# A change to a kernel

A Trainium2 kernel in Tile. Each change is traced through the code before it is run; then its result is given, and at the end why.

## The inputs

From the reference program:

~~~python
kernel_name = 'mk_xattn_ffn_d1_seqx_r4_11aa29'
~~~

The reference program's inputs, by name, type and shape:

~~~text
x: float32 [8, 512, 256]
ctx_2048: float32 [8, 512, 512]
mask_BxS2_fk1: float32 [8, 512]
L0_xattn_W_src: float32 [512, 512]
L0_xattn_b_src: float32 [512]
L0_xattn_W_tgt: float32 [256, 256]
L0_xattn_b_tgt: float32 [256]
L0_xattn_W_out: float32 [256, 512]
L0_xattn_b_out: float32 [256]
L0_ffn_gate_w: float32 [16, 256]
L0_ffn_w_gate: float32 [16, 256, 128]
L0_ffn_w_up: float32 [16, 256, 128]
L0_ffn_w_down: float32 [16, 128, 256]
L0_ffn_sw_gate: float32 [256, 128]
L0_ffn_sw_up: float32 [256, 128]
L0_ffn_sw_down: float32 [128, 256]
~~~

## The kernel

This version passes the check below.

~~~python
import math
from contextlib import ExitStack
import concourse.bass as bass
import concourse.tile as tile
from concourse import mybir
from concourse.masks import make_identity
from concourse._compat import with_exitstack
F32 = mybir.dt.float32
F32R = mybir.dt.float32r
F16 = mybir.dt.float16
BF16 = mybir.dt.bfloat16
I32 = mybir.dt.int32
AF = mybir.ActivationFunctionType
ALU = mybir.AluOpType
AX = mybir.AxisListType
PSUM = bass.MemoryType.PSUM
DRAM = bass.MemoryType.DRAM
@with_exitstack
def kernel_body(
    ctx: ExitStack,
    tc: tile.TileContext,
    x: bass.AP,
    cx: bass.AP,
    mask: bass.AP,
    W_src: bass.AP,
    b_src: bass.AP,
    W_tgt: bass.AP,
    b_tgt: bass.AP,
    W_out: bass.AP,
    b_out: bass.AP,
    gate_w: bass.AP,
    w_gate: bass.AP,
    w_up: bass.AP,
    w_down: bass.AP,
    sw_gate: bass.AP,
    sw_up: bass.AP,
    sw_down: bass.AP,
    out: bass.AP,
):
    nc = tc.nc
    P = 128
    B, S, D = x.shape
    CS = cx.shape[2]
    NH = 8
    HD = D // NH
    NT = S // P
    KC = CS // P
    E, _, H = w_gate.shape
    NE = E + 1
    TOPK = 8
    SCALE = 1.0 / math.sqrt(HD)
    LSH = 10.0 * math.log(2.0)
    NEG = -1.0e30
    EPS = 1e-5
    NSLOT = 8
    VW = 97
    WN = 1536
    FB = 1
    const = ctx.enter_context(tc.tile_pool(name="const", bufs=1))
    dram = ctx.enter_context(tc.tile_pool(name="dram", bufs=2, space=DRAM))
    small = ctx.enter_context(tc.tile_pool(name="small", bufs=2))
    ident = const.tile([P, P], F32, name="ident")
    make_identity(nc, ident)
    lsh = const.tile([P, 1], F32, name="lsh")
    nc.vector.memset(lsh, LSH)
    def rsqrt(dst, src, n, parts=P):
        half = small.tile([P, 8], F32, tag="rs_h", name="rs_h")[:parts, :n]
        tmp = small.tile([P, 8], F32, tag="rs_t", name="rs_t")[:parts, :n]
        itm = small.tile([P, 8], I32, tag="rs_i", name="rs_i")[:parts, :n]
        nc.vector.tensor_scalar(half, src, -0.5, None, ALU.mult)
        nc.vector.tensor_scalar(itm, src.bitcast(I32), 1, None, ALU.logical_shift_right)
        nc.vector.tensor_scalar(dst.bitcast(I32), itm, -1, 0x5F3759DF, ALU.mult, ALU.add)
        for _ in range(3):
            nc.vector.tensor_tensor(tmp, dst, dst, ALU.mult)
            nc.vector.tensor_tensor(tmp, tmp, half, ALU.mult)
            nc.vector.scalar_tensor_tensor(dst, tmp, 1.5, dst, ALU.add, ALU.mult)
    def ln_stats(xb):
        st = small.tile([P, NT, 6], F32, tag="ln_st", name="ln_st")
        mv = small.tile([P, NT, 2], F32, tag="ln_mv", name="ln_mv")
        ve = small.tile([P, NT], F32, tag="ln_ve", name="ln_ve")
        rs = small.tile([P, NT], F32, tag="ln_rs", name="ln_rs")
        for c in range(NT):
            nc.vector.bn_stats(st[:, c, :], xb[:, c, :])
            nc.vector.bn_aggr(mv[:, c, :], st[:, c, :])
        nc.vector.tensor_scalar(ve, mv[:, :, 1], EPS, None, ALU.add)
        rsqrt(rs, ve, NT)
        return mv, rs
    def split(hi, lo, src, hi_eng="act", lo_eng="dve"):
        if hi_eng == "act":
            nc.scalar.copy(hi, src)
        elif hi_eng == "dve":
            nc.vector.tensor_copy(hi, src)
        else:
            nc.gpsimd.tensor_scalar(hi, src, 1.0, None, ALU.mult)
        eng = nc.vector if lo_eng == "dve" else nc.gpsimd
        eng.tensor_tensor(lo, src, hi.bitcast(F32), ALU.subtract)
    def mm3(ps, lh, ll, rh, rl, start, stop):
        nc.tensor.matmul(ps, ll, rh, start=start, stop=False)
        nc.tensor.matmul(ps, lh, rl, start=False, stop=False)
        nc.tensor.matmul(ps, lh, rh, start=False, stop=stop)
    gwh = const.tile([P, 2, E], F32R, name="gwh")
    gwl = const.tile([P, 2, E], F32R, name="gwl")
    wpool = ctx.enter_context(tc.tile_pool(name="wpool", bufs=1))
    ap = ctx.enter_context(tc.tile_pool(name="ap", bufs=1))
    psS = ctx.enter_context(tc.tile_pool(name="psS", bufs=2, space=PSUM))
    pso = ctx.enter_context(tc.tile_pool(name="pso", bufs=1, space=PSUM))
    psm = ctx.enter_context(tc.tile_pool(name="psm", bufs=1, space=PSUM))
    psy = ctx.enter_context(tc.tile_pool(name="psy", bufs=1, space=PSUM))
    psg = ctx.enter_context(tc.tile_pool(name="psgu", bufs=1, space=PSUM))
    def misc(name):
        return psm.tile([P, 512], F32, tag="misc", name=name)
    def row(name, dt=F32, parts=P):
        return ap.tile([P, S], dt, tag="row", name=name, bufs=4)[:parts, :]
    def stage(name):
        return ap.tile([P, S], F32R, tag="stage", name=name, bufs=4)
    def n4(name):
        return ap.tile([P, NT, D], F32, tag="n4", name=name, bufs=2)
    xt = {}
    cxt = {}
    def load_x(b):
        xt[b] = ap.tile([P, NT, D], F32, tag="x", name=f"x{b}", bufs=3)
        nc.sync.dma_start(xt[b], x[b].rearrange("(c p) d -> p c d", p=P))
    def load_ctx(b):
        t = []
        for g in range(2):
            th = ap.tile([P, 2, CS], F32, tag="cx", name=f"cx{b}{g}", bufs=2)
            nc.sync.dma_start(th, cx[b, g * 256 : (g + 1) * 256, :].rearrange("(c p) f -> p c f", p=P))
            t += [th[:, 0, :], th[:, 1, :]]
        cxt[b] = t
    wsh = wpool.tile([P, KC, 2 * D], F32R, name="wsh")
    wsl = wpool.tile([P, KC, 2 * D], F32R, name="wsl")
    wth = wpool.tile([P, 2, D], F32R, name="wth")
    wtl = wpool.tile([P, 2, D], F32R, name="wtl")
    woh = wpool.tile([P, 4, D], F32R, name="woh")
    wol = wpool.tile([P, 4, D], F32R, name="wol")
    bkc = wpool.tile([P, 2], F32, name="bkc")
    bvc = wpool.tile([P, 2], F32, name="bvc")
    bqc = wpool.tile([P, 2], F32, name="bqc")
    bob = wpool.tile([P, D], F32, name="bob")
    mrow = dram.tile([B, S], F32, name="mrow", bufs=1)
    wdr = dram.tile([NE, P, WN], F32, name="wdr", bufs=1)
    load_x(0)
    load_ctx(0)
    wt_n = ap.tile([P, 2, D], F32, tag="x", name="wt_n", bufs=3)
    nc.sync.dma_start(wt_n, W_tgt.rearrange("(c p) f -> p c f", p=P))
    ws_n = []
    for g in range(2):
        t = n4(f"ws_n{g}").rearrange("p c d -> p (c d)").rearrange("p (c f) -> p c f", c=2)
        nc.sync.dma_start(t, W_src[g * 256 : (g + 1) * 256, :].rearrange("(c p) f -> p c f", p=P))
        ws_n += [t[:, 0, :], t[:, 1, :]]
    wo_n = ap.tile([P, 2, 2 * D], F32, tag="x", name="wo_n", bufs=3)
    nc.sync.dma_start(wo_n, W_out.rearrange("(c p) f -> p c f", p=P))
    with nc.allow_non_contiguous_dma("bias columns"):
        nc.sync.dma_start(bkc, b_src[0:D].rearrange("(c p) -> p c", p=P))
        nc.sync.dma_start(bvc, b_src[D : 2 * D].rearrange("(c p) -> p c", p=P))
        nc.sync.dma_start(bqc, b_tgt.rearrange("(c p) -> p c", p=P))
    nc.sync.dma_start(bob, b_out.unsqueeze(0).to_broadcast([P, D]))
    m8 = row("m8", parts=B)
    nc.sync.dma_start(m8, mask)
    nc.vector.tensor_scalar(m8, m8, 0.0, NEG, ALU.is_equal, ALU.mult)
    nc.sync.dma_start(mrow, m8)
    gw_n = row("gw_n", parts=E)[:, :D]
    nc.sync.dma_start(gw_n, gate_w)
    kst = [ap.tile([99, S], F32R, name=f"kst{i}") for i in range(NSLOT)]
    qst = [ap.tile([99, S], F32R, name=f"qst{i}") for i in range(NSLOT)]
    for i in range(NSLOT):
        nc.gpsimd.memset(kst[i][96:99, :].bitcast(F32), 1.0)
        nc.gpsimd.memset(qst[i][96:99, :].bitcast(F32), 1.0)
    v3s = [ap.tile([P, NT, NH, VW], BF16, name=f"v3_{i}") for i in range(2)]
    for i in range(2):
        nc.gpsimd.memset(v3s[i][:, :, :, HD : HD + 1], 1.0)
    def transposed(name, ins, n):
        ps = misc(name)
        for i, a in enumerate(ins):
            nc.tensor.transpose(ps[:, i * P : (i + 1) * P], a, ident)
        return ps[:, :n]
    for ic in range(2):
        ps = transposed(f"wtT{ic}", [wt_n[:, oc, ic * P : (ic + 1) * P] for oc in range(2)], D)
        split(wth[:, ic, :], wtl[:, ic, :], ps)
    for ic in range(KC):
        ps = transposed(f"wsT{ic}", [ws_n[oc][:, ic * P : (ic + 1) * P] for oc in range(4)], 2 * D)
        split(wsh[:, ic, :], wsl[:, ic, :], ps)
    for ic in range(4):
        ps = transposed(f"woT{ic}", [wo_n[:, oc, ic * P : (ic + 1) * P] for oc in range(2)], D)
        split(woh[:, ic, :], wol[:, ic, :], ps)
    onesf = row("onesf")[:, :P]
    nc.vector.memset(onesf, 1.0)
    bvf = row("bvf")[:, :D]
    bvh = stage("bvh")[:, :D]
    bvl = stage("bvl")[:, :D]
    for c in range(2):
        nc.vector.tensor_scalar(bvf[:, c * P : (c + 1) * P], onesf, bvc[:, c : c + 1], None, ALU.mult)
    split(bvh, bvl, bvf)
    psb = misc("psb")
    for c in range(2):
        mm3(psb[:, :D], bvh[:, c * P : (c + 1) * P], bvl[:, c * P : (c + 1) * P], woh[:, 2 + c, :], wol[:, 2 + c, :], c == 0, c == 1)
    nc.vector.tensor_tensor(bob, psb[:, :D], bob, ALU.add)
    gsq = row("gsq", parts=E)[:, :D]
    gss = small.tile([E, 1], F32, name="gss")
    grs = small.tile([E, 1], F32, name="grs")
    nc.vector.tensor_tensor(gsq, gw_n, gw_n, ALU.mult)
    nc.vector.tensor_reduce(gss, gsq, AX.X, ALU.add)
    nc.vector.tensor_scalar(gss, gss, 1e-24, None, ALU.max)
    rsqrt(grs, gss, 1, E)
    nc.vector.tensor_scalar(gw_n, gw_n, grs, None, ALU.mult)
    psgw = misc("psgw")
    for c in range(2):
        nc.tensor.transpose(psgw[:, c * E : (c + 1) * E], gw_n[:, c * P : (c + 1) * P], ident[:E, :E])
    split(gwh.rearrange("p c e -> p (c e)"), gwl.rearrange("p c e -> p (c e)"), psgw[:, : 2 * E])
    def prep_w(e):
        sg, su, sd = (w_gate[e], w_up[e], w_down[e]) if e < E else (sw_gate, sw_up, sw_down)
        raw = row(f"raw{e}")
        r4 = raw.rearrange("p (k j h) -> p k j h", k=2, j=2)
        rawd = row(f"rawd{e}")[:, :D]
        nc.sync.dma_start(r4[:, :, 0, :], sg.rearrange("(k p) h -> p k h", p=P))
        nc.sync.dma_start(r4[:, :, 1, :], su.rearrange("(k p) h -> p k h", p=P))
        nc.sync.dma_start(rawd, sd)
        w = wtile(f"wp{e}")
        split(w[:, 0:512], w[:, 512:1024], raw)
        split(w[:, 1024:1280], w[:, 1280:1536], rawd)
        nc.sync.dma_start(wdr[e], w.bitcast(F32))
    def wtile(name):
        return ap.tile([P, WN], F32R, tag="w", name=name, bufs=3)
    st = {}
    def prep_x(b):
        xb = xt[b]
        mv, rs = ln_stats(xb)
        xn = n4(f"xn{b}")
        for c in range(NT):
            nc.vector.tensor_scalar(xn[:, c, :], xb[:, c, :], mv[:, c, 0:1], rs[:, c : c + 1], ALU.subtract, ALU.mult)
        xh = ap.tile([P, 2, S], F32R, tag="xh", name=f"xh{b}")
        xl = ap.tile([P, 2, S], F32R, tag="xl", name=f"xl{b}")
        for k in range(2):
            ps = transposed(f"xT{b}{k}", [xn[:, c, k * P : (k + 1) * P] for c in range(NT)], S)
            split(xh[:, k, :], xl[:, k, :], ps)
        for c in range(NT):
            nc.gpsimd.tensor_tensor(xb[:, c, :], xb[:, c, :], bob, ALU.add)
        st[b] = {"xh": xh, "xl": xl}
    def prep_ctx(b):
        t = cxt[b]
        ch = ap.tile([P, KC, S], F32R, tag="ch", name=f"ch{b}")
        cl = ap.tile([P, KC, S], F32R, tag="cl", name=f"cl{b}")
        for c in range(NT):
            ps = transposed(f"cT{b}{c}", [t[c][:, k * P : (k + 1) * P] for k in range(KC)], S)
            p3 = ps.rearrange("p (k s) -> p k s", k=KC)
            split(ch[:, :, c * P : (c + 1) * P], cl[:, :, c * P : (c + 1) * P], p3)
        st[b]["ch"], st[b]["cl"] = ch, cl
    def slot(b, h):
        return (b * NH + h) % NSLOT
    def proj_q(b, m):
        s = st[b]
        mb = row(f"mb{b}{m}")
        nc.sync.dma_start(mb, mask[b : b + 1, :].to_broadcast([P, S]))
        ps = misc(f"q{b}{m}")
        for k in range(2):
            mm3(ps, wth[:, k, m * P : (m + 1) * P], wtl[:, k, m * P : (m + 1) * P], s["xh"][:, k, :], s["xl"][:, k, :], k == 0, k == 1)
        nc.vector.scalar_tensor_tensor(mb, ps, bqc[:, m : m + 1], mb, ALU.add, ALU.mult)
        qh = stage(f"qh{b}{m}")
        ql = stage(f"ql{b}{m}")
        split(qh, ql, mb, "act", "pool")
        for j in range(4):
            sl = slot(b, 4 * m + j)
            r = slice(j * HD, (j + 1) * HD)
            nc.sync.dma_start(qst[sl][0:32, :].bitcast(F32), qh[r, :].bitcast(F32))
            nc.sync.dma_start(qst[sl][32:64, :].bitcast(F32), qh[r, :].bitcast(F32))
            nc.sync.dma_start(qst[sl][64:96, :].bitcast(F32), ql[r, :].bitcast(F32))
    def proj_k(b, m):
        s = st[b]
        ps = misc(f"k{b}{m}")
        for k in range(KC):
            mm3(ps, wsh[:, k, m * P : (m + 1) * P], wsl[:, k, m * P : (m + 1) * P], s["ch"][:, k, :], s["cl"][:, k, :], k == 0, k == KC - 1)
        kh = stage(f"kh{b}{m}")
        kl = stage(f"kl{b}{m}")
        nc.scalar.activation(kh, ps, AF.Identity, bias=bkc[:, m : m + 1])
        nc.vector.scalar_tensor_tensor(kl, ps, bkc[:, m : m + 1], kh.bitcast(F32), ALU.add, ALU.subtract)
        for j in range(4):
            sl = slot(b, 4 * m + j)
            r = slice(j * HD, (j + 1) * HD)
            nc.sync.dma_start(kst[sl][0:32, :].bitcast(F32), kh[r, :].bitcast(F32))
            nc.sync.dma_start(kst[sl][32:64, :].bitcast(F32), kl[r, :].bitcast(F32))
            nc.sync.dma_start(kst[sl][64:96, :].bitcast(F32), kh[r, :].bitcast(F32))
            nc.sync.dma_start(kst[sl][96:97, :].bitcast(F32), mrow[b : b + 1, :])
    def proj_v(b, g):
        s = st[b]
        ps = misc(f"v{b}{g}")
        for i in range(2):
            c = 2 * g + i
            for k in range(KC):
                mm3(ps[:, i * D : (i + 1) * D], s["ch"][:, k, c * P : (c + 1) * P], s["cl"][:, k, c * P : (c + 1) * P], wsh[:, k, D : 2 * D], wsl[:, k, D : 2 * D], k == 0, k == KC - 1)
        v3 = v3s[b % 2]
        pv = ps.rearrange("p (i h d) -> p i h d", i=2, h=NH)
        cs = slice(2 * g, 2 * g + 2)
        b1 = v3[:, cs, :, 0:HD]
        b2 = v3[:, cs, :, HD + 1 : 2 * HD + 1]
        b3 = v3[:, cs, :, 2 * HD + 1 : 3 * HD + 1]
        r1 = row(f"vr{b}{g}").rearrange("p (i h d) -> p i h d", i=2, h=NH)
        nc.scalar.copy(b1, pv)
        nc.vector.tensor_tensor(r1, pv, b1, ALU.subtract)
        nc.vector.tensor_copy(b2, r1)
        nc.gpsimd.tensor_tensor(b3, r1, b2, ALU.subtract)
    def out_proj(b, nm, lh, ll, wk):
        xb = xt[b]
        for g in range(2):
            ps = misc(f"{nm}{b}{g}")
            for i in range(2):
                c = 2 * g + i
                for k in range(2):
                    mm3(ps[:, i * D : (i + 1) * D], lh[k][:, c * P : (c + 1) * P], ll[k][:, c * P : (c + 1) * P], woh[:, wk + k, :], wol[:, wk + k, :], k == 0, k == 1)
            xg = xb[:, 2 * g : 2 * g + 2, :].rearrange("p c d -> p (c d)")
            nc.vector.tensor_tensor(xg, ps, xg, ALU.add)
    def xpart(b):
        s = st[b]
        out_proj(b, "xo", [s["xh"][:, k, :] for k in range(2)], [s["xl"][:, k, :] for k in range(2)], 0)
    def scores_max(b, h):
        sl = slot(b, h)
        if h % 4 == 0:
            st[b][f"nm{h // 4}"] = small.tile([P, NT, 4], F32, tag="nm", name=f"nm{b}{h}")
        nm = st[b][f"nm{h // 4}"]
        for c in range(NT):
            ps = psS.tile([P, S], F32, tag="s", name=f"s1_{b}{h}{c}")
            nc.tensor.matmul(ps, qst[sl][0:97, c * P : (c + 1) * P], kst[sl][0:97, :], start=True, stop=True)
            nc.vector.tensor_reduce(nm[:, c, h % 4 : h % 4 + 1], ps, AX.X, ALU.max, negate=True)
    def max_rows(b, g):
        nm = st[b][f"nm{g}"]
        mx = small.tile([P, NT, 4, 2], F32R, tag="mx", name=f"mx{b}{g}")
        nc.vector.tensor_copy(mx[:, :, :, 0], nm)
        nc.vector.tensor_tensor(mx[:, :, :, 1], nm, mx[:, :, :, 0].bitcast(F32), ALU.subtract)
        ps = misc(f"mT{b}{g}")
        for c in range(NT):
            nc.tensor.transpose(ps[:8, c * P : (c + 1) * P], mx[:, c].rearrange("p h j -> p (h j)").bitcast(F32), ident)
        mt = row(f"mt{b}{g}", F32, 8)
        nc.scalar.copy(mt.bitcast(F32R), ps[:8, :])
        for j in range(4):
            nc.sync.dma_start(qst[slot(b, 4 * g + j)][97:99, :].bitcast(F32), mt[2 * j : 2 * j + 2, :])
    def probs(b, h):
        sl = slot(b, h)
        P4 = []
        for c in range(NT):
            ps = psS.tile([P, S], F32, tag="s", name=f"s2_{b}{h}{c}")
            nc.tensor.matmul(ps, kst[sl][0:99, c * P : (c + 1) * P], qst[sl][0:99, :], start=True, stop=True)
            p32 = row(f"p32_{b}{h}{c}")
            ph = ap.tile([P, S], F16, tag="ph", name=f"ph_{b}{h}{c}", bufs=6)
            pl = ap.tile([P, S], F16, tag="pl", name=f"pl_{b}{h}{c}", bufs=6)
            nc.scalar.activation(p32, ps, AF.Exp, bias=lsh, scale=SCALE)
            nc.scalar.activation(ph, ps, AF.Exp, bias=lsh, scale=SCALE)
            nc.gpsimd.tensor_tensor(pl, p32, ph, ALU.subtract)
            P4.append((ph, pl))
        return P4
    def attend(b, h, P4):
        s = st[b]
        v3 = v3s[b % 2]
        if h == 0:
            s["on"] = n4(f"on{b}")
        on = s["on"]
        po = pso.tile([P, NT, P], F32, tag="o", name=f"o{b}{h}")
        for k, (ph, pl) in enumerate(P4):
            for c in range(NT):
                nc.tensor.matmul(po[:, c, 0:VW], ph[:, c * P : (c + 1) * P], v3[:, k, h, :], start=(k == 0 and c == 0), stop=False, skip_group_check=True)
                nc.tensor.matmul(po[:, c, 0 : 2 * HD + 1], pl[:, c * P : (c + 1) * P], v3[:, k, h, 0 : 2 * HD + 1], start=False, stop=(k == NT - 1), skip_group_check=True)
        oc = ap.tile([P, NT, VW], F32, tag="oc", name=f"oc{b}{h}", bufs=2)
        nc.scalar.copy(oc, po[:, :, 0:VW])
        r = small.tile([P, NT, 1], F32, tag="orc", name=f"orc{b}{h}")
        nc.vector.reciprocal(r, oc[:, :, HD : HD + 1])
        t = ap.tile([P, NT, HD], F32, tag="ot", name=f"ot{b}{h}", bufs=2)
        nc.vector.tensor_tensor(t, oc[:, :, HD + 1 : 2 * HD + 1], oc[:, :, 2 * HD + 1 : VW], ALU.add)
        nc.vector.tensor_tensor(t, t, oc[:, :, 0:HD], ALU.add)
        nc.vector.tensor_tensor(on[:, :, h * HD : (h + 1) * HD], t, r.to_broadcast([P, NT, HD]), ALU.mult)
    def finish(b):
        on = st[b]["on"]
        oh, ol = [], []
        for k in range(2):
            ps = transposed(f"oT{b}{k}", [on[:, c, k * P : (k + 1) * P] for c in range(NT)], S)
            oh.append(stage(f"oh{b}{k}"))
            ol.append(stage(f"ol{b}{k}"))
            split(oh[k], ol[k], ps)
        out_proj(b, "oo", oh, ol, 2)
    fs = {}
    def ffn_prep(b):
        xb = xt[b]
        mv, rs = ln_stats(xb)
        xf = n4(f"xf{b}")
        for c in range(NT):
            nc.vector.tensor_scalar(xf[:, c, :], xb[:, c, :], mv[:, c, 0:1], rs[:, c : c + 1], ALU.subtract, ALU.mult)
        fh = ap.tile([P, 2, S], F32R, tag="fh", name=f"fh{b}", bufs=FB)
        fl = ap.tile([P, 2, S], F32R, tag="fl", name=f"fl{b}", bufs=FB)
        for k in range(2):
            ps = transposed(f"fT{b}{k}", [xf[:, c, k * P : (k + 1) * P] for c in range(NT)], S)
            split(fh[:, k, :], fl[:, k, :], ps)
        ss = small.tile([P, NT], F32, tag="ss", name=f"ss{b}")
        rn = small.tile([P, NT], F32, tag="rn", name=f"rn{b}")
        nc.vector.tensor_tensor(ss, rs, rs, ALU.mult)
        nc.vector.scalar_tensor_tensor(ss, ss, float(D), mv[:, :, 1], ALU.mult, ALU.mult)
        nc.vector.tensor_scalar(ss, ss, 1e-24, None, ALU.max)
        rsqrt(rn, ss, NT)
        lg = misc(f"lg{b}")[:, : NT * E].rearrange("p (c e) -> p c e", c=NT)
        for c in range(NT):
            for k in range(2):
                mm3(lg[:, c, :], fh[:, k, c * P : (c + 1) * P], fl[:, k, c * P : (c + 1) * P], gwh[:, k, :], gwl[:, k, :], k == 0, k == 1)
        sc = small.tile([P, NT, E], F32, tag="sc", name=f"sc{b}")
        nc.vector.tensor_tensor(sc, lg, rn.unsqueeze(2).to_broadcast([P, NT, E]), ALU.mult)
        nc.scalar.activation(sc, sc, AF.Tanh, scale=0.5)
        nc.vector.tensor_scalar(sc, sc, 0.5, 0.5, ALU.mult, ALU.add)
        t8 = small.tile([P, NT, TOPK], F32, tag="t8", name=f"t8{b}")
        rep = small.tile([P, NT, E], F32, tag="rep", name=f"rep{b}")
        for c in range(NT):
            nc.vector.max(t8[:, c, :], sc[:, c, :])
            nc.vector.match_replace(rep[:, c, :], t8[:, c, :], sc[:, c, :], 0.0)
        sm = small.tile([P, NT], F32, tag="sm", name=f"sm{b}")
        nc.vector.tensor_reduce(sm, t8, AX.X, ALU.add)
        nc.vector.tensor_scalar(sm, sm, 2.0, None, ALU.mult)
        nc.vector.reciprocal(sm, sm)
        nc.vector.tensor_tensor(sc, sc, rep, ALU.subtract)
        nc.vector.tensor_tensor(sc, sc, sm.unsqueeze(2).to_broadcast([P, NT, E]), ALU.mult)
        pc = misc(f"gT{b}")
        for c in range(NT):
            nc.tensor.transpose(pc[:E, c * P : (c + 1) * P], sc[:, c, :], ident)
        ct = row(f"ct{b}", parts=E)
        nc.scalar.copy(ct, pc[:E, :])
        cd = dram.tile([E, S], F32, tag="cd", name=f"cd{b}")
        nc.sync.dma_start(cd, ct)
        fs[b] = [fh, fl, cd, None, None]
    def up(b, e):
        fh, fl, cd = fs[b][:3]
        w = wtile(f"w{b}_{e}")
        nc.sync.dma_start(w.bitcast(F32), wdr[e])
        if e < E:
            cb = ap.tile([P, S], F32, tag="cb", name=f"cb{b}_{e}", bufs=3)
            nc.sync.dma_start(cb, cd[e : e + 1, :].to_broadcast([P, S]))
        g = psg.tile([P, S], F32, tag="g", name=f"g{b}_{e}")
        u = psg.tile([P, S], F32, tag="u", name=f"u{b}_{e}")
        for j, ps in ((0, g), (1, u)):
            for k in range(2):
                o = (2 * k + j) * H
                mm3(ps, w[:, o : o + H], w[:, 512 + o : 512 + o + H], fh[:, k, :], fl[:, k, :], k == 0, k == 1)
        a = ap.tile([P, S], F32, tag="act", name=f"act{b}_{e}", bufs=3)
        nc.scalar.activation(a, g, AF.Tanh, scale=0.5)
        nc.vector.scalar_tensor_tensor(a, a, 1.0, g, ALU.add, ALU.mult)
        if e < E:
            nc.gpsimd.tensor_tensor(a, a, cb, ALU.mult)
            nc.vector.tensor_tensor(a, u, a, ALU.mult)
        else:
            nc.vector.scalar_tensor_tensor(a, a, 0.5, u, ALU.mult, ALU.mult)
        hh = ap.tile([P, S], F32R, tag="hh", name=f"hh{b}_{e}", bufs=2)
        hl = ap.tile([P, S], F32R, tag="hl", name=f"hl{b}_{e}", bufs=2)
        split(hh, hl, a, "act", "dve")
        return w, hh, hl
    def down(b, e, w, hh, hl):
        y = fs[b][3]
        for c in range(NT):
            cs = slice(c * P, (c + 1) * P)
            o = y[:, c, :]
            nc.tensor.matmul(o, hl[:, cs], w[:, 1024:1280], start=(e == 0 and c % 2 == 0), stop=False, skip_group_check=True)
            nc.tensor.matmul(o, hh[:, cs], w[:, 1280:1536], start=False, stop=False, skip_group_check=True)
            nc.tensor.matmul(o, hh[:, cs], w[:, 1024:1280], start=False, stop=(e == NE - 1), skip_group_check=True)
    def expert(b, e):
        f = fs[b]
        if e == 0:
            f[3] = psy.tile([P, NT, D], F32, tag="y", name=f"y{b}")
        cur = (b, e, *up(b, e))
        if f[4] is not None:
            down(*f[4])
        f[4] = cur
        if e == NE - 1:
            down(*cur)
            xb = xt[b]
            for c in range(0, NT, 2):
                nc.vector.tensor_tensor(xb[:, c : c + 2, :], f[3][:, c : c + 2, :], xb[:, c : c + 2, :], ALU.add)
            nc.sync.dma_start(out[b].rearrange("(c p) d -> p c d", p=P), xb)
    units = [(b, e) for b in range(B) for e in range(NE)]
    done = [0]
    def experts(n, last):
        for _ in range(n):
            if done[0] < len(units) and units[done[0]][0] <= last:
                expert(*units[done[0]])
                done[0] += 1
    prep_x(0)
    prep_ctx(0)
    proj_q(0, 0)
    proj_k(0, 0)
    proj_v(0, 0)
    proj_v(0, 1)
    load_x(1)
    load_ctx(1)
    xpart(0)
    for h in range(4):
        scores_max(0, h)
    max_rows(0, 0)
    pend = None
    we = 0
    for b in range(B):
        nb = b + 1 < B
        for h in range(NH):
            if h == 0:
                proj_q(b, 1)
                proj_k(b, 1)
            cur = (b, h, probs(b, h))
            if pend is not None:
                attend(*pend)
            pend = cur
            if h == 0:
                if b > 0:
                    finish(b - 1)
                    if b > 1:
                        experts(NE, b - 2)
                    ffn_prep(b - 1)
            elif h == 1:
                scores_max(b, 4)
                scores_max(b, 5)
            elif h == 2:
                scores_max(b, 6)
                scores_max(b, 7)
                max_rows(b, 1)
            if nb:
                if h == 2:
                    st[b + 1] = {}
                    prep_x(b + 1)
                elif h == 3:
                    prep_ctx(b + 1)
                    if b + 2 < B:
                        load_x(b + 2)
                        load_ctx(b + 2)
                elif h == 4:
                    proj_q(b + 1, 0)
                    proj_k(b + 1, 0)
                elif h == 5:
                    proj_v(b + 1, 0)
                    scores_max(b + 1, 0)
                    scores_max(b + 1, 1)
                elif h == 6:
                    scores_max(b + 1, 2)
                    scores_max(b + 1, 3)
                    max_rows(b + 1, 0)
                    proj_v(b + 1, 1)
                elif h == 7:
                    xpart(b + 1)
            if b == 0:
                for _ in range(3 if h == 0 else 2):
                    if we < NE:
                        prep_w(we)
                        we += 1
            else:
                experts(3 if h == 1 else 2, b - 1)
    attend(*pend)
    finish(B - 1)
    experts(NE, B - 2)
    ffn_prep(B - 1)
    experts(NE, B - 1)
_INS = ['x', 'ctx_2048', 'mask_BxS2_fk1', 'L0_xattn_W_src', 'L0_xattn_b_src', 'L0_xattn_W_tgt', 'L0_xattn_b_tgt', 'L0_xattn_W_out', 'L0_xattn_b_out', 'L0_ffn_gate_w', 'L0_ffn_w_gate', 'L0_ffn_w_up', 'L0_ffn_w_down', 'L0_ffn_sw_gate', 'L0_ffn_sw_up', 'L0_ffn_sw_down']
_OUTS = [((8, 512, 256), 'float32')]
def kernel(**inputs):
    import numpy as _np
    import concourse.bacc as _bacc
    import concourse.tile as _tile
    from concourse import mybir as _mybir
    from concourse.bass_utils import run_bass_kernel_spmd as _run
    nc = _bacc.Bacc("TRN2", target_bir_lowering=False, num_devices=1)
    arrays, args = {}, []
    for name in _INS:
        a = _np.ascontiguousarray(inputs[name])
        if a.dtype.kind in "iu":
            a = a.astype(_np.int64)
        arrays[f"in_{name}_dram"] = a
        args.append(nc.dram_tensor(f"in_{name}_dram", a.shape, _mybir.dt.from_np(a.dtype), kind="ExternalInput").ap())
    for i, (shape, dtype) in enumerate(_OUTS):
        dt = _mybir.dt.from_np(_np.dtype(dtype))
        args.append(nc.dram_tensor(f"out_{i}_dram", shape, dt, kind="ExternalOutput").ap())
    with _tile.TileContext(nc) as tc:
        kernel_body(tc, *args)
    r = _run(nc, [arrays], core_ids=[0])
    got = tuple(r.results[0][f"out_{i}_dram"] for i in range(len(_OUTS)))
    return got[0]
~~~

## The check

Each version is built for the chip and then run in the instruction-level simulator with its race detector on. The run must end, and the outputs must be finite and agree with the reference within bounds. A version can fail by a data race, a semaphore race, a deadlock, NaN or inf, wrong values, a read of memory that it has not written, or a refusal by the build. The simulator fills memory that was never written with NaN and refuses most reads of bytes that still belong to an earlier tile. Tile gives a tile its slot at its first write; tiles of one tag take their slots in the order in which the code first writes them, while other ready work may be reordered; a deadlock over slots is found when the kernel is built. The race detector takes semaphore waits and drains, with what follows from them, as order. Queue order serves between TensorE's matmuls and transposes, except in the row-tile case below; on another engine it does not order a compute instruction's write after an earlier compute instruction's read, whatever the distance. It also counts as data races, when nothing orders them, two engines on one PSUM bank and 32-partition quadrant, reads included; two matmuls from different row tiles of one tiling mode into one bank and quadrant; and two Pool instructions in which different Q7 cores both read or both write the same 16 partitions, the cores being counted from each operand's start partition. A wait on an engine's compute instruction covers its earlier compute instructions. Most reads of SBUF or PSUM bytes last written under another tensor's name are refused, padding included.

## Change 1, to the kernel above

~~~diff
--- before.py
+++ after.py
@@ -52,10 +52,9 @@
     LSH = 10.0 * math.log(2.0)
     NEG = -1.0e30
     EPS = 1e-5
-    NSLOT = 8
     VW = 97
     WN = 1536
-    FB = 1
+    FB = 2
     const = ctx.enter_context(tc.tile_pool(name="const", bufs=1))
     dram = ctx.enter_context(tc.tile_pool(name="dram", bufs=2, space=DRAM))
     small = ctx.enter_context(tc.tile_pool(name="small", bufs=2))
@@ -102,15 +101,13 @@
     gwl = const.tile([P, 2, E], F32R, name="gwl")
     wpool = ctx.enter_context(tc.tile_pool(name="wpool", bufs=1))
     ap = ctx.enter_context(tc.tile_pool(name="ap", bufs=1))
-    psS = ctx.enter_context(tc.tile_pool(name="psS", bufs=2, space=PSUM))
-    pso = ctx.enter_context(tc.tile_pool(name="pso", bufs=1, space=PSUM))
-    psm = ctx.enter_context(tc.tile_pool(name="psm", bufs=1, space=PSUM))
+    psm = ctx.enter_context(tc.tile_pool(name="psm", bufs=4, space=PSUM))
     psy = ctx.enter_context(tc.tile_pool(name="psy", bufs=1, space=PSUM))
     psg = ctx.enter_context(tc.tile_pool(name="psgu", bufs=1, space=PSUM))
     def misc(name):
         return psm.tile([P, 512], F32, tag="misc", name=name)
     def row(name, dt=F32, parts=P):
-        return ap.tile([P, S], dt, tag="row", name=name, bufs=4)[:parts, :]
+        return ap.tile([P, S], dt, tag="row", name=name, bufs=2)[:parts, :]
     def stage(name):
         return ap.tile([P, S], F32R, tag="stage", name=name, bufs=4)
     def n4(name):
@@ -122,10 +119,10 @@
         nc.sync.dma_start(xt[b], x[b].rearrange("(c p) d -> p c d", p=P))
     def load_ctx(b):
         t = []
-        for g in range(2):
-            th = ap.tile([P, 2, CS], F32, tag="cx", name=f"cx{b}{g}", bufs=2)
-            nc.sync.dma_start(th, cx[b, g * 256 : (g + 1) * 256, :].rearrange("(c p) f -> p c f", p=P))
-            t += [th[:, 0, :], th[:, 1, :]]
+        for c in range(NT):
+            th = ap.tile([P, CS], F32, tag="cx", name=f"cx{b}{c}", bufs=2)
+            nc.sync.dma_start(th, cx[b, c * P : (c + 1) * P, :])
+            t.append(th)
         cxt[b] = t
     wsh = wpool.tile([P, KC, 2 * D], F32R, name="wsh")
     wsl = wpool.tile([P, KC, 2 * D], F32R, name="wsl")
@@ -137,7 +134,8 @@
     bvc = wpool.tile([P, 2], F32, name="bvc")
     bqc = wpool.tile([P, 2], F32, name="bqc")
     bob = wpool.tile([P, D], F32, name="bob")
-    mrow = dram.tile([B, S], F32, name="mrow", bufs=1)
+    kscr = dram.tile([2 * B, 67, 4, S], F32, name="kscr", bufs=1)
+    qscr = dram.tile([2 * B, 65, 4, S], F32, name="qscr", bufs=1)
     wdr = dram.tile([NE, P, WN], F32, name="wdr", bufs=1)
     load_x(0)
     load_ctx(0)
@@ -158,17 +156,16 @@
     m8 = row("m8", parts=B)
     nc.sync.dma_start(m8, mask)
     nc.vector.tensor_scalar(m8, m8, 0.0, NEG, ALU.is_equal, ALU.mult)
-    nc.sync.dma_start(mrow, m8)
+    o16 = row("o16", parts=16)
+    nc.gpsimd.memset(o16, 1.0)
+    for g in range(2):
+        nc.sync.dma_start(kscr[:, 64].rearrange("(b g) j s -> b g j s", g=2)[:, g], m8.unsqueeze(1).to_broadcast([B, 4, S]))
+    nc.sync.dma_start(kscr[:, 65:67].rearrange("n r j s -> n (r j) s"), o16.unsqueeze(1).to_broadcast([16, 8, S]))
+    nc.sync.dma_start(qscr[:, 64], o16.unsqueeze(1).to_broadcast([16, 4, S]))
     gw_n = row("gw_n", parts=E)[:, :D]
     nc.sync.dma_start(gw_n, gate_w)
-    kst = [ap.tile([99, S], F32R, name=f"kst{i}") for i in range(NSLOT)]
-    qst = [ap.tile([99, S], F32R, name=f"qst{i}") for i in range(NSLOT)]
-    for i in range(NSLOT):
-        nc.gpsimd.memset(kst[i][96:99, :].bitcast(F32), 1.0)
-        nc.gpsimd.memset(qst[i][96:99, :].bitcast(F32), 1.0)
-    v3s = [ap.tile([P, NT, NH, VW], BF16, name=f"v3_{i}") for i in range(2)]
-    for i in range(2):
-        nc.gpsimd.memset(v3s[i][:, :, :, HD : HD + 1], 1.0)
+    v3 = ap.tile([P, NT, NH, VW], BF16, name="v3")
+    nc.gpsimd.memset(v3[:, :, :, HD : HD + 1], 1.0)
     def transposed(name, ins, n):
         ps = misc(name)
         for i, a in enumerate(ins):
@@ -245,8 +242,9 @@
             p3 = ps.rearrange("p (k s) -> p k s", k=KC)
             split(ch[:, :, c * P : (c + 1) * P], cl[:, :, c * P : (c + 1) * P], p3)
         st[b]["ch"], st[b]["cl"] = ch, cl
-    def slot(b, h):
-        return (b * NH + h) % NSLOT
+    def stack(b, h):
+        q, k = st[b][f"stk{h // 4}"]
+        return q[:, h % 4, :], k[:, h % 4, :]
     def proj_q(b, m):
         s = st[b]
         mb = row(f"mb{b}{m}")
@@ -258,12 +256,13 @@
         qh = stage(f"qh{b}{m}")
         ql = stage(f"ql{b}{m}")
         split(qh, ql, mb, "act", "pool")
-        for j in range(4):
-            sl = slot(b, 4 * m + j)
-            r = slice(j * HD, (j + 1) * HD)
-            nc.sync.dma_start(qst[sl][0:32, :].bitcast(F32), qh[r, :].bitcast(F32))
-            nc.sync.dma_start(qst[sl][32:64, :].bitcast(F32), qh[r, :].bitcast(F32))
-            nc.sync.dma_start(qst[sl][64:96, :].bitcast(F32), ql[r, :].bitcast(F32))
+        n = 2 * b + m
+        nc.sync.dma_start(qscr[n, 0:32].rearrange("r j s -> j r s"), qh.bitcast(F32))
+        nc.sync.dma_start(qscr[n, 32:64].rearrange("r j s -> j r s"), ql.bitcast(F32))
+        t = ap.tile([99, 4, S], F32R, tag="qst", name=f"qst{b}{m}", bufs=2)
+        nc.sync.dma_start(t[0:32].bitcast(F32), qscr[n, 0:32])
+        nc.sync.dma_start(t[32:97].bitcast(F32), qscr[n])
+        s[f"q{m}"] = t
     def proj_k(b, m):
         s = st[b]
         ps = misc(f"k{b}{m}")
@@ -273,13 +272,13 @@
         kl = stage(f"kl{b}{m}")
         nc.scalar.activation(kh, ps, AF.Identity, bias=bkc[:, m : m + 1])
         nc.vector.scalar_tensor_tensor(kl, ps, bkc[:, m : m + 1], kh.bitcast(F32), ALU.add, ALU.subtract)
-        for j in range(4):
-            sl = slot(b, 4 * m + j)
-            r = slice(j * HD, (j + 1) * HD)
-            nc.sync.dma_start(kst[sl][0:32, :].bitcast(F32), kh[r, :].bitcast(F32))
-            nc.sync.dma_start(kst[sl][32:64, :].bitcast(F32), kl[r, :].bitcast(F32))
-            nc.sync.dma_start(kst[sl][64:96, :].bitcast(F32), kh[r, :].bitcast(F32))
-            nc.sync.dma_start(kst[sl][96:97, :].bitcast(F32), mrow[b : b + 1, :])
+        n = 2 * b + m
+        nc.sync.dma_start(kscr[n, 32:64].rearrange("r j s -> j r s"), kh.bitcast(F32))
+        nc.sync.dma_start(kscr[n, 0:32].rearrange("r j s -> j r s"), kl.bitcast(F32))
+        t = ap.tile([99, 4, S], F32R, tag="kst", name=f"kst{b}{m}", bufs=2)
+        nc.sync.dma_start(t[0:32].bitcast(F32), kscr[n, 32:64])
+        nc.sync.dma_start(t[32:99].bitcast(F32), kscr[n])
+        s[f"stk{m}"] = (s[f"q{m}"], t)
     def proj_v(b, g):
         s = st[b]
         ps = misc(f"v{b}{g}")
@@ -287,7 +286,6 @@
             c = 2 * g + i
             for k in range(KC):
                 mm3(ps[:, i * D : (i + 1) * D], s["ch"][:, k, c * P : (c + 1) * P], s["cl"][:, k, c * P : (c + 1) * P], wsh[:, k, D : 2 * D], wsl[:, k, D : 2 * D], k == 0, k == KC - 1)
-        v3 = v3s[b % 2]
         pv = ps.rearrange("p (i h d) -> p i h d", i=2, h=NH)
         cs = slice(2 * g, 2 * g + 2)
         b1 = v3[:, cs, :, 0:HD]
@@ -312,33 +310,34 @@
         s = st[b]
         out_proj(b, "xo", [s["xh"][:, k, :] for k in range(2)], [s["xl"][:, k, :] for k in range(2)], 0)
     def scores_max(b, h):
-        sl = slot(b, h)
+        qs, ks = stack(b, h)
         if h % 4 == 0:
             st[b][f"nm{h // 4}"] = small.tile([P, NT, 4], F32, tag="nm", name=f"nm{b}{h}")
         nm = st[b][f"nm{h // 4}"]
         for c in range(NT):
-            ps = psS.tile([P, S], F32, tag="s", name=f"s1_{b}{h}{c}")
-            nc.tensor.matmul(ps, qst[sl][0:97, c * P : (c + 1) * P], kst[sl][0:97, :], start=True, stop=True)
+            ps = psm.tile([P, S], F32, tag="misc", name=f"s1_{b}{h}{c}")
+            nc.tensor.matmul(ps, qs[0:97, c * P : (c + 1) * P], ks[0:97, :], start=True, stop=True)
             nc.vector.tensor_reduce(nm[:, c, h % 4 : h % 4 + 1], ps, AX.X, ALU.max, negate=True)
     def max_rows(b, g):
         nm = st[b][f"nm{g}"]
-        mx = small.tile([P, NT, 4, 2], F32R, tag="mx", name=f"mx{b}{g}")
-        nc.vector.tensor_copy(mx[:, :, :, 0], nm)
-        nc.vector.tensor_tensor(mx[:, :, :, 1], nm, mx[:, :, :, 0].bitcast(F32), ALU.subtract)
+        mx = small.tile([P, NT, 2, 4], F32R, tag="mx", name=f"mx{b}{g}")
+        nc.vector.tensor_copy(mx[:, :, 0, :], nm)
+        nc.vector.tensor_tensor(mx[:, :, 1, :], nm, mx[:, :, 0, :].bitcast(F32), ALU.subtract)
         ps = misc(f"mT{b}{g}")
         for c in range(NT):
-            nc.tensor.transpose(ps[:8, c * P : (c + 1) * P], mx[:, c].rearrange("p h j -> p (h j)").bitcast(F32), ident)
+            nc.tensor.transpose(ps[:8, c * P : (c + 1) * P], mx[:, c].rearrange("p j h -> p (j h)").bitcast(F32), ident)
         mt = row(f"mt{b}{g}", F32, 8)
         nc.scalar.copy(mt.bitcast(F32R), ps[:8, :])
-        for j in range(4):
-            nc.sync.dma_start(qst[slot(b, 4 * g + j)][97:99, :].bitcast(F32), mt[2 * j : 2 * j + 2, :])
+        ms = dram.tile([2, 4, S], F32, tag="ms", name=f"ms{b}{g}")
+        nc.sync.dma_start(ms.rearrange("j h s -> (j h) s"), mt)
+        nc.sync.dma_start(st[b][f"stk{g}"][0][97:99].bitcast(F32), ms)
     def probs(b, h):
-        sl = slot(b, h)
+        qs, ks = stack(b, h)
         P4 = []
         for c in range(NT):
-            ps = psS.tile([P, S], F32, tag="s", name=f"s2_{b}{h}{c}")
-            nc.tensor.matmul(ps, kst[sl][0:99, c * P : (c + 1) * P], qst[sl][0:99, :], start=True, stop=True)
-            p32 = row(f"p32_{b}{h}{c}")
+            ps = psm.tile([P, S], F32, tag="misc", name=f"s2_{b}{h}{c}")
+            nc.tensor.matmul(ps, ks[0:99, c * P : (c + 1) * P], qs[0:99, :], start=True, stop=True)
+            p32 = ap.tile([P, S], F32, tag="p32", name=f"p32_{b}{h}{c}", bufs=3)
             ph = ap.tile([P, S], F16, tag="ph", name=f"ph_{b}{h}{c}", bufs=6)
             pl = ap.tile([P, S], F16, tag="pl", name=f"pl_{b}{h}{c}", bufs=6)
             nc.scalar.activation(p32, ps, AF.Exp, bias=lsh, scale=SCALE)
@@ -348,11 +347,10 @@
         return P4
     def attend(b, h, P4):
         s = st[b]
-        v3 = v3s[b % 2]
         if h == 0:
             s["on"] = n4(f"on{b}")
         on = s["on"]
-        po = pso.tile([P, NT, P], F32, tag="o", name=f"o{b}{h}")
+        po = psm.tile([P, NT, P], F32, tag="misc", name=f"o{b}{h}")
         for k, (ph, pl) in enumerate(P4):
             for c in range(NT):
                 nc.tensor.matmul(po[:, c, 0:VW], ph[:, c * P : (c + 1) * P], v3[:, k, h, :], start=(k == 0 and c == 0), stop=False, skip_group_check=True)
@@ -392,10 +390,14 @@
         nc.vector.scalar_tensor_tensor(ss, ss, float(D), mv[:, :, 1], ALU.mult, ALU.mult)
         nc.vector.tensor_scalar(ss, ss, 1e-24, None, ALU.max)
         rsqrt(rn, ss, NT)
+        lt = misc(f"lt{b}")
+        for k in range(2):
+            mm3(lt[:E, :], gwh[:, k, :], gwl[:, k, :], fh[:, k, :], fl[:, k, :], k == 0, k == 1)
+        ls = row(f"ls{b}", parts=E)
+        nc.scalar.copy(ls, lt[:E, :])
         lg = misc(f"lg{b}")[:, : NT * E].rearrange("p (c e) -> p c e", c=NT)
         for c in range(NT):
-            for k in range(2):
-                mm3(lg[:, c, :], fh[:, k, c * P : (c + 1) * P], fl[:, k, c * P : (c + 1) * P], gwh[:, k, :], gwl[:, k, :], k == 0, k == 1)
+            nc.tensor.transpose(lg[:, c, :], ls[:, c * P : (c + 1) * P], ident[:E, :E])
         sc = small.tile([P, NT, E], F32, tag="sc", name=f"sc{b}")
         nc.vector.tensor_tensor(sc, lg, rn.unsqueeze(2).to_broadcast([P, NT, E]), ALU.mult)
         nc.scalar.activation(sc, sc, AF.Tanh, scale=0.5)
@@ -432,7 +434,7 @@
             for k in range(2):
                 o = (2 * k + j) * H
                 mm3(ps, w[:, o : o + H], w[:, 512 + o : 512 + o + H], fh[:, k, :], fl[:, k, :], k == 0, k == 1)
-        a = ap.tile([P, S], F32, tag="act", name=f"act{b}_{e}", bufs=3)
+        a = ap.tile([P, S], F32, tag="act", name=f"act{b}_{e}", bufs=2)
         nc.scalar.activation(a, g, AF.Tanh, scale=0.5)
         nc.vector.scalar_tensor_tensor(a, a, 1.0, g, ALU.add, ALU.mult)
         if e < E:
@@ -477,8 +479,6 @@
     prep_ctx(0)
     proj_q(0, 0)
     proj_k(0, 0)
-    proj_v(0, 0)
-    proj_v(0, 1)
     load_x(1)
     load_ctx(1)
     xpart(0)
@@ -490,18 +490,18 @@
     for b in range(B):
         nb = b + 1 < B
         for h in range(NH):
-            if h == 0:
-                proj_q(b, 1)
-                proj_k(b, 1)
             cur = (b, h, probs(b, h))
             if pend is not None:
                 attend(*pend)
             pend = cur
             if h == 0:
+                proj_v(b, 0)
+                proj_v(b, 1)
+                proj_q(b, 1)
+                proj_k(b, 1)
+            if h == 0:
                 if b > 0:
                     finish(b - 1)
-                    if b > 1:
-                        experts(NE, b - 2)
                     ffn_prep(b - 1)
             elif h == 1:
                 scores_max(b, 4)
@@ -523,14 +523,12 @@
                     proj_q(b + 1, 0)
                     proj_k(b + 1, 0)
                 elif h == 5:
-                    proj_v(b + 1, 0)
                     scores_max(b + 1, 0)
                     scores_max(b + 1, 1)
                 elif h == 6:
                     scores_max(b + 1, 2)
                     scores_max(b + 1, 3)
                     max_rows(b + 1, 0)
-                    proj_v(b + 1, 1)
                 elif h == 7:
                     xpart(b + 1)
             if b == 0:
@@ -539,7 +537,7 @@
                         prep_w(we)
                         we += 1
             else:
-                experts(3 if h == 1 else 2, b - 1)
+                experts(3 if h == 1 else 2, b - 1 if h > 0 else b - 2)
     attend(*pend)
     finish(B - 1)
     experts(NE, B - 2)
~~~

### Trace

1. The diff in order.
   - `NSLOT` goes; `FB` 1 → 2 (tags `fh`, `fl`).
   - `psS` and `pso` go; `psm` gets 4 bufs, and scores and `po` now use tag `misc`.
   - `row` goes from 4 to 2 bufs.
   - `load_ctx`: four `[P, CS]` tiles on two `cx` slots.
   - `mrow` is replaced by DRAM `kscr`, `qscr`; a new row tile `o16` fills their constant rows.
   - Fixed `kst`/`qst` tiles become tags `kst`, `qst`, `[99, 4, S]`, two each; one `v3`.
   - `proj_q`, `proj_k`, `max_rows` go through DRAM; `mx` layout is now (j, h).
   - `p32` gets its own tag, 3 bufs; `act` drops to 2.
   - `ffn_prep`: logits are formed transposed, staged in row tile `ls`, transposed back.
   - The main loop moves `proj_v`, `proj_q(b, 1)`, `proj_k(b, 1)` and the trailing experts.

2. PSUM count. `misc` takes 4 banks. `y` is `[P, NT, D]` fp32, 4·256·4 = 4096 bytes, so 2 banks. `g` and `u` take one each. That is 8, exactly the PSUM size.

3. SBUF growth. S = 512, D = 256, and CS = 512, since `p3` splits 512 columns into KC blocks of 128. Per partition: `fh`+`fl` gain 8192 bytes, `p32` gains 6144. `row` loses 4096, `act` 2048, `cx` 4096 (two 4 KiB to two 2 KiB tiles), `v3` 4·8·97·2 = 6208. The stacks were 16·2048 = 32768 and are now 4·8192 = 32768. The net is −2112 bytes, so space does not grow.

4. Contents of the stacks. `kscr` rows 0:32 hold kl, 32:64 kh, 64 the mask, 65:67 ones. `t[0:32]` receives kh; `t[32:99]` receives kl, kh, mask, ones, ones: 67 rows. `qscr` rows are qh, ql, ones; `t[0:32]` = qh and `t[32:97]` = qh, ql, ones. The wanted pairing was k = (kh, kl, kh, mask), q = (qh, qh, ql, 1). Sending ql to 32:64 of the scratch puts it at tile rows 64:96, as wanted. Rows 97:99 of q come from `ms` before `probs` reads `qs[0:99, :]`; `scores_max` reads only 0:97. No unwritten byte is read.

5. Head order in max rows. `mx` is (j, h), so transposed row j·4+h lands in `ms[j, h]`, and `[97:99]` over (4, S) receives it row by row. This agrees with `qs = q[:, h % 4, :]`.

6. Row tag with two slots: does every stretch of code keep at most two live row tiles? The first writes in code order are `m8` (DMA of the mask), `o16` (memset), `gw_n` (DMA of `gate_w`), `onesf` (memset), `bvf`, `gsq`, then the later tiles such as `mb` and `raw`.
   - `m8` and `o16` take the two slots. The last use of `m8` is the two `kscr[:, 64]` stores, that of `o16` the `kscr[:, 65:67]` and `qscr[:, 64]` stores. Both end without any later row tile.
   - `gw_n` takes one freed slot. `onesf` takes the other when the second is freed.
   - `bvf` is written by `nc.vector.tensor_scalar(bvf[:, c * P : (c + 1) * P], onesf, bvc[:, c : c + 1], None, ALU.mult)`. Its first write needs a third slot while `onesf` is its own operand.

7. Can either holder be released before `bvf` is written? `onesf` cannot: its readers are exactly the two `bvf` writes. `gw_n` is read by `nc.vector.tensor_tensor(gsq, gw_n, gw_n, ALU.mult)`, rewritten by `nc.vector.tensor_scalar(gw_n, gw_n, grs, None, ALU.mult)`, and read last by the transposes into `psgw`. Those last steps need `grs`, hence `gss`, hence `gsq`. `gsq` is itself a row tile, and its first write comes after that of `bvf` in the code.
   - So `bvf` waits for `gw_n`, `gw_n` waits for `gsq`, and `gsq` waits behind `bvf` in its tag's order.
   - Reordering other ready work gives no way out, since first writes of one tag keep code order. With four bufs the live set `gw_n`, `onesf`, `bvf` fitted, with `gsq` as the fourth.

8. Could slicing exempt `gw_n`? `row("gw_n", parts=E)[:, :D]` is a slice of a full `[P, S]` tile of tag `row`, so the slot is held whole. `psb` and `psgw` belong to `misc`, which has 4 slots, and do not alter this. The cycle stands on every schedule.

9. The `cx` tag: `load_ctx(0)` writes four tiles on two slots before `prep_ctx(0)` appears. `cx02` waits for the transposes of `cx00`, which use `t[c]` for c in order and need no later `cx` tile. Those transposes can be scheduled ahead of the waiting load, so this is no cycle of its own.

10. The `x` tag: `load_x(3)` at b = 1, h = 3 needs the slot of x0, freed by the last expert of batch 0. Taking E = 16 (17 `prep_w` calls fit 3 + 7·2), experts run 3 + 6·2 = 15 in b = 1 and 2 at b = 2, h = 0. That is before `prep_x(3)` at b = 2, h = 2, and none of it reads x3. Reordering resolves it.

11. `FB = 2` serves the overlap: at b = 2, h = 0, `ffn_prep(1)` writes its `fh` while units 15 and 16 of batch 0 still read theirs. Two slots suffice.

12. The single `v3`: at h = 0, `attend(*pend)` for (b−1, 7) comes before `proj_v(b, 0)`, so the old values are read first and Tile orders the overwrite. Column `HD` of ones is outside the three blocks written.

13. New logits: `lt[:E, :]` is TensorE into one bank, copied by ScalarE to `ls`, then transposed with `ident[:E, :E]`. Operand memories are legal: SBUF inputs, PSUM outputs.

14. Weighing. Stacks, scratch layout, PSUM and space close. The one certain fault is the two-slot `row` tag during setup, where `gw_n` and `onesf` hold both slots and `bvf` needs one. It is met while scheduling, before any value is computed. The forecast is a deadlock over slots found at the build.

Verdict before the run: it deadlocks (chance of passing: 4 in 100).

### Result

The version deadlocked.

~~~text
DeadlockException: Deadlock detected!
Tile cx02_106 (needed by I-107, InstDMACopy from kernel.py::124) is waiting for a slot of tag 'cx' of pool 'ap' (bufs=2); all of that tag's slots are held by cx00_102, cx01_104.
Tile bvf_195 (needed by I-198, InstTensorScalarPtr from kernel.py::189) is waiting for a slot of tag 'row' of pool 'ap' (bufs=2); all of that tag's slots are held by gw_n_131, onesf_193.
Tile x3_2460 (needed by I-2461, InstDMACopy from kernel.py::119) is waiting for a slot of tag 'x' of pool 'ap' (bufs=3); all of that tag's slots are held by x0_100, x1_361, x2_1036.
If the tiles on a line above must be live at the same time, raise bufs= for their tag or give some of them another tag.
  line 565, in kernel: with _tile.TileContext(nc) as tc:
~~~

## Trying a fix

Steps 6 to 8 found this fault: on the `row` line, `bvf_195` waits while `gw_n_131` and `onesf_193` hold both slots (bufs=2). The repair must end the overlap; loading `gw_n` only after `bvf` keeps two slots and adds no SBUF.

~~~diff
--- before.py
+++ after.py
@@ -163,6 +163,4 @@
     nc.sync.dma_start(kscr[:, 65:67].rearrange("n r j s -> n (r j) s"), o16.unsqueeze(1).to_broadcast([16, 8, S]))
     nc.sync.dma_start(qscr[:, 64], o16.unsqueeze(1).to_broadcast([16, 4, S]))
-    gw_n = row("gw_n", parts=E)[:, :D]
-    nc.sync.dma_start(gw_n, gate_w)
     v3 = ap.tile([P, NT, NH, VW], BF16, name="v3")
     nc.gpsimd.memset(v3[:, :, :, HD : HD + 1], 1.0)
@@ -193,4 +191,6 @@
         mm3(psb[:, :D], bvh[:, c * P : (c + 1) * P], bvl[:, c * P : (c + 1) * P], woh[:, 2 + c, :], wol[:, 2 + c, :], c == 0, c == 1)
     nc.vector.tensor_tensor(bob, psb[:, :D], bob, ALU.add)
+    gw_n = row("gw_n", parts=E)[:, :D]
+    nc.sync.dma_start(gw_n, gate_w)
     gsq = row("gsq", parts=E)[:, :D]
     gss = small.tile([E, 1], F32, name="gss")
~~~

`onesf` and `bvf` now take the slots of `m8` and `o16`. `gw_n` follows once `onesf` is read, and `gsq` once `bvf` is split; neither release needs a later row tile. Later code holds at most `raw` and `rawd` together. The waits of `cx02` and `x3` should then resolve, as steps 9 and 10 argue. SBUF and PSUM totals do not change. The remaining risk is a fault in the DRAM stacks or the longer main loop that the deadlock hid. Chance of passing: 83 in 100.

The patched version passed the check.

The pass confirms that the `row` order was the fault and that the other two waits in the message needed no edit of their own. The patch cures it, not run on a chip. It gives up the early load of `gate_w`, which now waits for a slot that `onesf` or `bvf` frees. "must end the overlap" is too strong: `gw_n` in a tag of its own would also serve. No other place needs mending.

## Why change 1 failed

The case turns on a settled rule of Tile: first writes of one tag keep code order, and a slot is free only after its holder's last use. `row` with `bufs=4` protected these lines before the change, since `gw_n`, `onesf`, `bvf` and `gsq` had a slot each.

The other two waits came from the same stop. `psb` needs `bvf`, and the `cT` tiles whose transposes free the context tiles follow `psb` in tag `misc`. `bob` needs `psb`, and `prep_x` adds `bob` into x0, so x0 kept its slot.

On a chip. The build stops while the instructions are being ordered, so no program exists and nothing reaches a chip.

The trace in hindsight. The forecast of the deadlock was right, and steps 6 and 7 decided it. The byte net of −2112, eight PSUM banks and 67 and 65 scratch rows recount correctly.

Step 9 missed the link that the `cx00` transposes fill `misc` tiles ordered after `psb`, so `cx02` appears in the message although it is no cycle of its own. Step 10 rested on E = 16. The patched version keeps the four context tiles on two slots and the order of the `load_x` calls, and it passed, which bears out the conclusions of steps 9 and 10.

To carry over. When a change lowers the buffers of a shared tag, list its tiles in first-write order and check whether a holder's last use depends on a later tile of the same tag for which no slot is left; then trace other waiting tags in the message back to that tile.
